# A change to a kernel

A Trainium2 kernel in Tile. Each change is traced through the code before it is run; then its result is given, and at the end why.

## The inputs

From the reference program:

~~~python
kernel_name = 'mk_adaln_ffn_d2_seqx_r4_bd91c2'
~~~

The reference program's inputs, by name, type and shape:

~~~text
x: float32 [128, 64, 1024]
cond_128: float32 [128, 128]
fside_S_0: float32 [64]
L0_cond_W0: float32 [128, 128]
L0_cond_b0: float32 [128]
L0_cond_W1: float32 [128, 128]
L0_cond_b1: float32 [128]
L0_cond_W2: float32 [128, 8]
L0_cond_b2: float32 [8]
L0_cond_weight: float32 [8, 64, 64, 1]
L0_cond_bias_k: float32 [8, 64]
L0_ffn_W_base: float32 [1024, 1024]
L0_ffn_b_base: float32 [1024]
L0_ffn_W_gate: float32 [8, 1024]
L0_ffn_W_thr: float32 [1, 1024]
L0_ffn_b_thr: float32 [1]
L0_ffn_A: float32 [8, 16, 1024]
L0_ffn_B: float32 [8, 1024, 16]
L1_cond_weight: float32 [64, 16, 9]
L1_cond_c_weight: float32 [64, 128]
L1_ffn_gate_w: float32 [8, 1024]
L1_ffn_base_w: float32 [1024, 1024]
L1_ffn_base_b: float32 [1024]
L1_ffn_lora_A: float32 [8, 16, 1024]
L1_ffn_lora_B: float32 [8, 1024, 16]
~~~

## The kernel

This version passes the check below.

~~~python
from contextlib import ExitStack
import concourse.bass as bass
import concourse.tile as tile
from concourse import mybir
from concourse.masks import make_identity
from concourse._compat import with_exitstack
F32 = mybir.dt.float32
FR = mybir.dt.float32r
U32 = mybir.dt.uint32
AF = mybir.ActivationFunctionType
ALU = mybir.AluOpType
AX = mybir.AxisListType
PSUM = bass.MemoryType.PSUM
DRAM = bass.MemoryType.DRAM
P = 128
H = 1024
KC = H // P
KH = KC // 2
NBLK = 64
NSUP = NBLK // 2
E = 8
ER = 128
NG = ER + 10
CUT = {
    "a": (290, ((NG, 0, 152), (0, 152, 442)), 0),
    "b": (292, ((0, 442, 732), (0, 732, H)), 580),
}
NR = 292
NCOL = 2 * 290 + 2 * 292
@with_exitstack
def two_layers(
    ctx: ExitStack,
    tc: tile.TileContext,
    x: bass.AP,
    chain: bass.AP,
    rows: bass.AP,
    mixwb: bass.AP,
    w0a: bass.AP,
    w0b: bass.AP,
    bias0: bass.AP,
    lb0: bass.AP,
    toep: bass.AP,
    w1a: bass.AP,
    w1b: bass.AP,
    bias1: bass.AP,
    lb1: bass.AP,
    out: bass.AP,
):
    nc = tc.nc
    const = ctx.enter_context(tc.tile_pool(name="const", bufs=1))
    dram = ctx.enter_context(tc.tile_pool(name="dram", bufs=1, space=DRAM))
    wa_pool = ctx.enter_context(tc.tile_pool(name="wa", bufs=1))
    xin = ctx.enter_context(tc.tile_pool(name="xin", bufs=2))
    half = ctx.enter_context(tc.tile_pool(name="half", bufs=1))
    small = ctx.enter_context(tc.tile_pool(name="small", bufs=2))
    res = ctx.enter_context(tc.tile_pool(name="res", bufs=2))
    ps_m = ctx.enter_context(tc.tile_pool(name="ps_m", bufs=2, space=PSUM))
    ps_c = ctx.enter_context(tc.tile_pool(name="ps_c", bufs=6, space=PSUM))
    def psm(name):
        return ps_m.tile([P, 512], F32, name=name, tag="m")
    def psc(name):
        return ps_c.tile([P, 512], F32, name=name, tag="c")
    start = tc.tile_pool(name="start", bufs=1)
    startup = start.__enter__()
    warm = startup.tile([P, 512], mybir.dt.bfloat16, name="warm")
    nc.vector.memset(warm, 0.0)
    hot = startup.tile([P, 1], F32, name="hot")
    nc.scalar.activation(hot, warm[:, 0:1], AF.Gelu)
    chain_sb = startup.tile([P, 3 * P + E + 64 + 2], F32, name="chain_sb")
    nc.sync.dma_start(out=chain_sb, in_=chain)
    mixwb_sb = startup.tile([P, 64 * 65], F32, name="mixwb_sb")
    nc.gpsimd.memset(mixwb_sb[:, 0 : 32 * 65], 0.0)
    nc.vector.memset(mixwb_sb[:, 32 * 65 :], 0.0)
    for q in range(4):
        nc.sync.dma_start(out=mixwb_sb[0:E, q * 1040 : (q + 1) * 1040], in_=mixwb[:, q * 1040 : (q + 1) * 1040])
    attT = startup.tile([P, P], F32, name="attT")
    nc.vector.memset(attT, 0.0)
    rows_sb = startup.tile([P, E + 64], F32, name="rows_sb")
    nc.scalar.dma_start(out=rows_sb, in_=rows[0 : E + 64].partition_broadcast(P))
    bthr_sb = const.tile([P, 1], F32, name="bthr_sb")
    nc.scalar.dma_start(out=bthr_sb, in_=rows[E + 64 :].partition_broadcast(P))
    cond_sb, cW0_sb, cW1_sb, cW2_sb, cwT_sb, cb0_sb, cb1_sb = (
        chain_sb[:, c0:c1]
        for c0, c1 in (
            (0, P), (P, 2 * P), (2 * P, 3 * P), (3 * P, 3 * P + E), (3 * P + E, 3 * P + E + 64),
            (3 * P + E + 64, 3 * P + E + 65), (3 * P + E + 65, 3 * P + E + 66),
        )
    )
    cb2_sb, fs_sb = rows_sb[:, 0:E], rows_sb[:, E : E + 64]
    mixw_sb, mixb_sb = mixwb_sb[:, 0 : 64 * 64], mixwb_sb[:, 64 * 64 :]
    ident = const.tile([P, P], F32, name="ident")
    make_identity(nc, ident)
    iota = const.tile([P, E], F32, name="iota")
    nc.gpsimd.iota(iota, pattern=[[1, E]], base=0, channel_multiplier=0, allow_small_or_imprecise_dtypes=True)
    diag = const.tile([P, 4, 2, P], F32, name="diag", tag="toep")
    nc.gpsimd.memset(diag, 0.0)
    nbthr = const.tile([P, 1], F32, name="nbthr")
    nc.vector.tensor_scalar_mul(nbthr, bthr_sb, -1.0)
    def xtile(name, slot):
        return xin.tile([P, 8 * (P + 1)], F32, name=name, tag=f"x{slot}")
    def load_x(i):
        t = xtile(f"x_{i}", i // 2 % 2)
        nc.sync.dma_start(out=t[:, 0:H], in_=x[i])
        return t[:, 0:H]
    def split(t, raw, c):
        nc.scalar.copy(t[:, 0, c], raw)
        nc.vector.tensor_sub(t[:, 1, c], raw, t[:, 0, c].bitcast(F32))
    class Weights:
        def __init__(self, src, layer, g):
            self.src, self.layer, self.g = src, layer, g
            self.n = CUT[g][0]
            self.w = {}
            self.raw = {}
        def __getitem__(self, p):
            return self.w[p]
        def alloc(self, pool):
            for p in range(1, 8):
                self.w[p] = pool.tile(
                    [P, 2, KH, self.n], FR, name=f"w{self.layer}{self.g}{p}", tag=f"w{self.g}{p}"
                )
        def load(self, k, *room):
            n, q0 = self.n, 0
            for r in room:
                q1 = min(q0 + r.shape[1] // n, 4)
                nc.sync.dma_start(
                    out=r[:, 0 : (q1 - q0) * n].rearrange("p (q c) -> p q c", c=n), in_=self.src[k][:, q0:q1]
                )
                for q in range(q0, q1):
                    self.raw[k, (1, 7, 3, 2)[q]] = r[:, (q - q0) * n : (q - q0 + 1) * n]
                q0 = q1
        def sums(self, k, room=None):
            r1, r2, r3, r7 = (self.raw[k, p] for p in (1, 2, 3, 7))
            if room is None:
                room = res.tile([P, NR], F32, name=f"ws{self.layer}{self.g}{k}", tag="c11", bufs=2)
            t2 = self.raw[k, 6] = room[:, 0 : self.n]
            self.raw[k, 5], self.raw[k, 4] = r1, r2
            return (
                lambda: nc.gpsimd.tensor_sub(r1, r7, r1),
                lambda: nc.gpsimd.tensor_sub(t2, r3, r1),
                lambda: nc.gpsimd.tensor_sub(r7, r3, r7),
                lambda: nc.gpsimd.tensor_sub(r2, r2, t2),
            )
        def split(self, p, k):
            split(self.w[p], self.raw[k, p], k)
        def work(self, k):
            t1, t2, t3, t4 = self.sums(k)
            self.split(1, k)
            self.split(2, k)
            t1()
            t2()
            self.split(3, k)
            t3()
            t4()
            for p in (5, 6, 7, 4):
                self.split(p, k)
    def lora(src, name):
        t = const.tile([P, 2, NCOL], FR, name=name, tag="lora")
        def fill():
            for n, _, off in CUT.values():
                for d in range(2):
                    c = slice(off + d * n, off + d * n + n)
                    r = res.tile([P, NR], F32, name=f"{name}_{off}_{d}", tag="c11", bufs=2)[:, 0:n]
                    nc.sync.dma_start(out=r, in_=src[:, c])
                    split(t, r, c)
        return t, fill
    def bias_row(src, name):
        t = const.tile([P, H], F32, name=name, tag="bias")
        nc.scalar.dma_start(out=t, in_=src.partition_broadcast(P))
        return t
    order = tc.manual_schedule()
    order.__enter__()
    def spin(name, n):
        t = psc(name)
        for _ in range(n):
            nc.tensor.matmul(t, lhsT=warm[:, 0:P], rhs=warm, start=True, stop=True)
    W0a = Weights(w0a, 0, "a")
    W0b = Weights(w0b, 0, "b")
    W1a = Weights(w1a, 1, "a")
    W1b = Weights(w1b, 1, "b")
    W0a.alloc(wa_pool)
    for k in range(KH):
        W0a.load(k, startup.tile([P, 4 * W0a.n], F32, name=f"st0a{k}"))
    xs = {t: load_x(t) for t in (1, 0)}
    queue = [(1, 0), (1, 1), (2, 0), (1, 2), (2, 1), (1, 3), (2, 2), (2, 3)]
    queue += [(p, k) for p in (3, 6, 7, 5, 4) for k in range(KH)]
    def fill(n):
        for _ in range(min(n, len(queue))):
            W0a.split(*queue.pop(0))
    sums0 = [W0a.sums(k, startup.tile([P, NR], F32, name=f"ts0a{k}")) for k in range(KH)]
    spin("spin0", 8)
    hid = psm("hid0")
    nc.tensor.matmul(hid[:, 0:P], lhsT=cW0_sb, rhs=cond_sb, start=True, stop=True)
    h1 = startup.tile([P, P], F32, name="h1")
    nc.scalar.activation(h1, hid[:, 0:P], AF.Gelu, bias=cb0_sb)
    spin("spin1", 1)
    hid = psm("hid1")
    nc.tensor.matmul(hid[:, 0:P], lhsT=cW1_sb, rhs=h1, start=True, stop=True)
    h2 = startup.tile([P, P], F32, name="h2")
    nc.scalar.activation(h2, hid[:, 0:P], AF.Gelu, bias=cb1_sb)
    nc.scalar.activation(hot, h2[:, 0:1], AF.Exp)
    spin("spin2", 1)
    lg_ps = psm("lg_ps")
    nc.tensor.matmul(lg_ps[:, 0:E], lhsT=h2, rhs=cW2_sb, start=True, stop=True)
    spin("spin3", 6)
    lg = startup.tile([P, E], F32, name="lg")
    nc.vector.tensor_add(lg, lg_ps[:, 0:E], cb2_sb)
    nmx = startup.tile([P, 1], F32, name="nmx0")
    nc.vector.tensor_reduce(nmx, lg, AX.X, ALU.max, negate=True)
    fill(1)
    att = startup.tile([P, E], F32, name="att")
    asum = startup.tile([P, 1], F32, name="asum")
    nc.scalar.activation(att, lg, AF.Exp, bias=nmx, accum_out=asum)
    arec = startup.tile([P, 1], F32, name="arec")
    nc.vector.reciprocal(arec, asum)
    nc.vector.tensor_scalar_mul(att, att, arec)
    fill(1)
    at_ps = psm("at_ps")
    nc.tensor.transpose(at_ps[0:E, 0:P], att, ident)
    nc.vector.tensor_copy(attT[0:E], at_ps[0:E, 0:P])
    spin("spin4", 2)
    ab_ps = psm("ab_ps")
    nc.tensor.matmul(ab_ps[:, 0:64], lhsT=attT, rhs=mixb_sb, start=True, stop=True)
    ab = startup.tile([P, 64], F32, name="ab")
    nc.vector.tensor_copy(ab, ab_ps[:, 0:64])
    aggb = dram.tile([NBLK, P], F32, name="aggb")
    nc.scalar.dma_start(out=aggb.rearrange("n (b o) -> (n b) o", b=2), in_=ab)
    fill(4)
    for k in range(KH):
        sums0[k][0]()
        sums0[k][1]()
    agg = startup.tile([P, 64, 64], F32, name="agg")
    av = agg.rearrange("b i o -> b (i o)")
    for q in range(8):
        mp = psc(f"mp_{q}")
        nc.tensor.matmul(mp, lhsT=attT, rhs=mixw_sb[:, q * 512 : (q + 1) * 512], start=True, stop=True)
        if q % 2:
            nc.vector.tensor_copy(av[:, q * 512 : (q + 1) * 512], mp)
        else:
            nc.scalar.copy(av[:, q * 512 : (q + 1) * 512], mp)
        if q % 2:
            fill((1, 1, 2, 2)[q // 2])
    cx_ps = psm("cx_ps")
    nc.tensor.matmul(cx_ps[:, 0:64], lhsT=cond_sb, rhs=cwT_sb, start=True, stop=True)
    spin("spin5", 8)
    cx = startup.tile([P, 64], F32, name="cx")
    nc.vector.tensor_add(cx, cx_ps[:, 0:64], fs_sb)
    ctxb = dram.tile([NBLK, P], F32, name="ctxb")
    for t in (1, 0):
        for b in range(2):
            nc.sync.dma_start(
                out=diag[64 * b : 64 * b + 64, t, 0, 64 * b : 64 * b + 64], in_=agg[2 * t + b : 2 * t + b + 1]
            )
    aggd = dram.tile([P, 64, 64], F32, name="aggd")
    nc.sync.dma_start(out=aggd, in_=agg)
    nc.scalar.dma_start(out=ctxb.rearrange("n (b o) -> (n b) o", b=2), in_=cx)
    for n in (2, 3):
        for k in range(KH):
            sums0[k][n]()
    fill(8)
    x1 = [dram.tile([P, KC, P], F32, name=f"x1_{i}", tag=f"x1_{i}") for i in range(NBLK)]
    SLOT = {"A21": "ta", "A22": "tb", "A12": "tb", "S1": "tc", "A11": "td"}
    class Tokens:
        def __init__(self, name):
            self.name = name
            self.op = {}
            self.t = {}
        def new(self, p):
            self.t[p] = half.tile([P, KH, P], F32, name=f"{p}_{self.name}", tag=SLOT[p])
        def parts(self, p):
            h = half.tile([P, KH, P], FR, name=f"h{p}_{self.name}", tag="h" + p)
            nc.scalar.copy(h, self.t[p])
            l = half.tile([P, KH, P], FR, name=f"l{p}_{self.name}", tag="l" + p)
            nc.vector.tensor_sub(l, self.t[p], h.bitcast(F32))
            self.op[p] = (h, l)
        def s1(self, eng=nc.gpsimd):
            self.new("S1")
            eng.tensor_add(self.t["S1"], self.t["A21"], self.t["A22"])
        def s2(self):
            self.t["S2"] = t = self.t["A11"]
            nc.vector.tensor_sub(t, self.t["S1"], t)
        def s3(self):
            self.t["S3"] = t = self.t["A21"]
            nc.vector.tensor_sub(t, self.t["A11"], t)
        def s4(self):
            self.t["S4"] = t = self.t["A12"]
            nc.vector.tensor_sub(t, t, self.t["S2"])
        def all(self, fill):
            self.block(0, 0)
            self.parts("A11")
            self.block(1, 0)
            self.block(1, 1)
            self.s1(nc.vector)
            self.parts("A22")
            self.s3()
            self.s2()
            self.parts("S2")
            self.block(0, 1)
            fill(4)
            self.parts("A12")
            fill(2)
            self.s4()
            self.parts("S3")
            fill(2)
            self.parts("S1")
            fill(2)
            self.parts("S4")
            fill(10)
            self.plus(1)
            self.plus(0)
    LEFT = {1: "A11", 2: "A12", 3: "S4", 4: "A22", 5: "S1", 6: "S2", 7: "S3"}
    def prod(p, ps, tok, w, n, first):
        h, l = tok.op[LEFT[p]]
        wt = w[p]
        for k in range(KH):
            for m, (lhs, rhs) in enumerate(((h, 0), (h, 1), (l, 0))):
                nc.tensor.matmul(
                    ps[:, 0:n], lhsT=lhs[:, k], rhs=wt[:, rhs, k],
                    start=first and k == 0 and m == 0, stop=k == KH - 1 and m == 2,
                    skip_group_check=not first,
                )
    class Nothing:
        def __getattr__(self, name):
            return lambda *_: None
    class Pair:
        def __init__(self, src, layer, Wa, Wb, B, gating):
            self.name = src.name
            self.src = src
            self.W, self.B = {"a": Wa, "b": Wb}, B
            self.gating = gating
            self.bank = {}
            self.r = {}
            self.hw = {}
        def prod(self, g, p):
            b = {1: "X", 2: "X", 6: "Y", 7: "Y", 5: "Z", 3: "Z", 4: "V"}[p]
            first = p in (1, 6, 5, 4)
            if first:
                self.bank[g + b] = psc(f"{g}{b}_{self.name}")
            prod(p, self.bank[g + b], self.src, self.W[g], CUT[g][0], first)
        def rtile(self, g, what, bufs=1):
            t = res.tile([P, NR], F32, name=f"{what}_{g}{self.name}", tag=what, bufs=bufs)
            self.r[g + what] = t
            return t[:, 0 : CUT[g][0]]
        def keep(self, g):
            nc.scalar.copy(self.rtile(g, "p1", 2), self.bank[g + "X"][:, 0 : CUT[g][0]])
        def part(self, g, what):
            n = CUT[g][0]
            nc.vector.tensor_add(self.rtile(g, what), self.bank[g + "Y"][:, 0:n], self.r[g + "p1"][:, 0:n])
            if what == "r1":
                self.add_resid(nc.gpsimd, self.r[g + "r1"], g, 0, 1)
        def both(self, g):
            n = CUT[g][0]
            p1 = self.r[g + "p1"]
            nc.vector.tensor_add(p1[:, 0:n], self.bank[g + "Z"][:, 0:n], p1[:, 0:n])
            self.add_resid(nc.gpsimd, self.r[g + "r2"], g, 1, 0)
            self.add_resid(nc.gpsimd, p1, g, 1, 1)
        def gate(self, t):
            nm = f"{self.name}_{t}"
            hw = small.tile([P, NG], F32, name=f"hw_{nm}", tag="hw", bufs=1)
            if t == 0:
                src = self.bank["aX"]
            else:
                src = hw
                nc.vector.tensor_add(src, self.bank["aV"][:, 0:NG], self.r["ar2"][:, 0:NG])
            w = self.gating(nm, src[:, ER:NG])
            nc.vector.tensor_mul(
                hw[:, 0:ER].rearrange("p (e r) -> p e r", e=E),
                src[:, 0:ER].rearrange("p (e r) -> p e r", e=E),
                w.unsqueeze(2).to_broadcast([P, E, 16]),
            )
            self.hw[t] = hw
        def turn(self, t):
            nm = f"{self.name}_{t}"
            tp = psm(f"tp_{nm}")
            nc.tensor.transpose(tp[:, 0:P], self.hw[t][:, 0:ER], ident)
            hh = small.tile([P, P], FR, name=f"hh_{nm}", tag="hh")
            hl = small.tile([P, P], FR, name=f"hl_{nm}", tag="hl")
            nc.scalar.copy(hh, tp[:, 0:P])
            nc.vector.tensor_sub(hl, tp[:, 0:P], hh.bitcast(F32))
            self.hw[t] = (hh, hl)
        def moe(self, g, b):
            t, d = {"X": (0, 0), "Z": (0, 1), "V": (1, 0), "Y": (1, 1)}[b]
            n, _, off = CUT[g]
            hh, hl = self.hw[t]
            c = slice(off + d * n, off + (d + 1) * n)
            bh, bl = self.B[:, 0, c], self.B[:, 1, c]
            for m, (lhs, rhs) in enumerate(((hh, bh), (hh, bl), (hl, bh))):
                nc.tensor.matmul(
                    self.bank[g + b][:, 0:n], lhsT=lhs, rhs=rhs, start=False, stop=m == 2,
                    skip_group_check=True,
                )
        def add_resid(self, eng, dst, g, t, d, other=None):
            o, c0, c1 = CUT[g][1][d]
            for v, a0, a1 in self.src.resid(t, c0, c1):
                dd = dst[:, o + a0 - c0 : o + a1 - c0]
                src = dd if other is None else other[:, o + a0 - c0 : o + a1 - c0]
                if len(v.shape) == 3:
                    dd = dd.rearrange("p (u v) -> p u v", u=v.shape[1])
                    src = src.rearrange("p (u v) -> p u v", u=v.shape[1])
                eng.tensor_add(dd, src, v)
        def done(self, g, b):
            t, d = {"X": (0, 0), "Z": (0, 1), "V": (1, 0), "Y": (1, 1)}[b]
            o, c0, c1 = CUT[g][1][d]
            m = o + c1 - c0
            if b == "X":
                self.rtile(g, "c11", 2)
                dst = self.r[g + "c11"]
                self.add_resid(nc.vector, dst, g, 0, 0, self.bank[g + "X"])
            else:
                dst = src = self.r[g + {"Z": "r1", "V": "r2", "Y": "p1"}[b]]
                if g + b == "bZ":
                    self.rtile(g, "c11", 2)
                    dst = self.r[g + "c11"]
                nc.vector.tensor_add(dst[:, o:m], self.bank[g + b][:, o:m], src[:, o:m])
            self.src.store(t, c0, c1, dst[:, o:m])
    def pieces(v, row, c0, c1):
        _, nrow, width = v.shape
        boxes = []
        c = c0
        while c < c1:
            u, a = row(c // width), c % width
            if a or c1 - c < width:
                m = min(width - a, c1 - c)
                boxes.append((v[:, u, a : a + m], c, c + m))
            else:
                k = 1
                while c + (k + 1) * width <= c1 and row(c // width + k) == u + k:
                    k += 1
                m = k * width
                boxes.append((v[:, u : u + k], c, c + m))
            c += m
        return boxes
    def gate0(nm, g):
        mx = small.tile([P, 1], F32, name=f"nm_{nm}", tag="nm")
        nc.vector.tensor_reduce(mx, g[:, 0:E], AX.X, ALU.max, negate=True)
        ex = small.tile([P, E], F32, name=f"ex_{nm}", tag="ex")
        es = small.tile([P, 1], F32, name=f"es_{nm}", tag="es")
        nc.scalar.activation(ex, g[:, 0:E], AF.Exp, bias=mx, accum_out=es)
        th = small.tile([P, 1], F32, name=f"th_{nm}", tag="th")
        nc.scalar.activation(th, g[:, E : E + 1], AF.Exp, bias=nbthr, scale=-1.0)
        nc.vector.tensor_scalar(th, th, 1.0, 8.0, ALU.add, ALU.mult)
        nc.vector.reciprocal(th, th)
        er = small.tile([P, 1], F32, name=f"er_{nm}", tag="er")
        nc.vector.reciprocal(er, es)
        ad = small.tile([P, E], F32, name=f"ad_{nm}", tag="ad")
        nc.vector.tensor_scalar(ad, ex, er, th, ALU.mult, ALU.subtract)
        nc.vector.tensor_scalar_max(ad, ad, 0.0)
        ws = small.tile([P, 1], F32, name=f"ws_{nm}", tag="ws")
        nc.vector.tensor_reduce(ws, ad, AX.X, ALU.add)
        wz = small.tile([P, 1], F32, name=f"wz_{nm}", tag="wz")
        nc.vector.scalar_tensor_tensor(wz, ws, 0.0, ws, ALU.is_equal, ALU.add)
        nc.vector.reciprocal(wz, wz)
        w = small.tile([P, E], F32, name=f"w_{nm}", tag="wt")
        nc.vector.tensor_scalar(w, ad, wz, 2.0, ALU.mult, ALU.mult)
        return w
    class Source0(Tokens):
        def __init__(self, j):
            super().__init__(f"a{j}")
            self.j = j
            self.x = {}
            self.ab = {}
        def loads(self, after=None):
            for t in (1, 0):
                i = 2 * self.j + t
                self.x[t] = load_x(i)
            self.mixing()
        def mixing(self):
            for t in (1, 0):
                i = 2 * self.j + t
                if i:
                    self.ab[t] = res.tile([P, P], F32, name=f"ab_{i}", tag="ab", bufs=1)
                else:
                    self.ab[t] = startup.tile([P, P], F32, name="ab_0")
                nc.scalar.dma_start(out=self.ab[t], in_=aggb[i].partition_broadcast(P))
                if self.j == 0:
                    continue
                dg = diag[:, 2 * (self.j % 2) + t, 0, :]
                for b in range(2):
                    nc.scalar.dma_start(out=dg[64 * b : 64 * b + 64, 64 * b : 64 * b + 64], in_=aggd[2 * i + b])
        def block(self, t, n):
            p = (("A11", "A12"), ("A21", "A22"))[t][n]
            self.new(p)
            m = psm(f"mx_{self.name}_{t}_{n}")
            xt = self.x[t]
            dg = diag[:, 2 * (self.j % 2) + t, 0, :]
            for q in range(KH):
                k = KH * n + q
                nc.tensor.matmul(
                    m[:, q * P : (q + 1) * P], lhsT=xt[:, k * P : (k + 1) * P], rhs=dg, start=True, stop=True
                )
            nc.vector.tensor_add(
                self.t[p],
                m.rearrange("p (k c) -> p k c", k=KH),
                self.ab[t].unsqueeze(1).to_broadcast([P, KH, P]),
            )
        def plus(self, t):
            nc.gpsimd.tensor_add(self.x[t], self.x[t], bias0_sb)
        def resid(self, t, c0, c1):
            return pieces(self.x[t].rearrange("p (t s) -> p s t", s=8), lambda u: (u + 4) % 8, c0, c1)
        def store(self, t, c0, c1, src):
            o = x1[2 * self.j + t].rearrange("p s t -> p (s t)")
            nc.sync.dma_start(out=o[:, c0:c1], in_=src)
        def residual(self):
            pass
    def gate1(nm, g):
        mx = small.tile([P, E], F32, name=f"mx_{nm}", tag="ex")
        nc.vector.max(mx, g[:, 0:E])
        ix = small.tile([P, E], U32, name=f"ix_{nm}", tag="ix")
        nc.vector.max_index(ix, mx, g[:, 0:E])
        df = small.tile([P, 1], F32, name=f"df_{nm}", tag="nm")
        nc.vector.tensor_sub(df, mx[:, 1:2], mx[:, 0:1])
        w2 = small.tile([P, 1], F32, name=f"w2_{nm}", tag="es")
        nc.scalar.activation(w2, df, AF.Exp)
        w1_ = small.tile([P, 1], F32, name=f"w1_{nm}", tag="th")
        nc.vector.tensor_scalar(w1_, w2, 1.0, 0.5, ALU.add, ALU.mult)
        nc.vector.reciprocal(w1_, w1_)
        nc.vector.tensor_mul(w2, w2, w1_)
        o1 = small.tile([P, E], F32, name=f"o1_{nm}", tag="ad")
        nc.vector.scalar_tensor_tensor(
            o1, iota, ix[:, 0:1], w1_.to_broadcast([P, E]), ALU.is_equal, ALU.mult
        )
        o2 = small.tile([P, E], F32, name=f"o2_{nm}", tag="ad2")
        nc.vector.scalar_tensor_tensor(
            o2, iota, ix[:, 1:2], w2.to_broadcast([P, E]), ALU.is_equal, ALU.mult
        )
        w = small.tile([P, E], F32, name=f"w_{nm}", tag="wt")
        nc.vector.tensor_add(w, o1, o2)
        return w
    class Source1(Tokens):
        def __init__(self, j):
            super().__init__(f"b{j}")
            self.j = j
            self.x = {}
            self.ab = {}
            self.r = {}
        def loads(self):
            for t in (1, 0):
                i = 2 * self.j + t
                xf = xtile(f"xc_{i}", 0)
                xc = xf.rearrange("p (s t) -> p s t", s=8)
                nc.gpsimd.memset(xc[0:64, :, 0:1], 0.0)
                nc.gpsimd.memset(xc[64:128, :, P : P + 1], 0.0)
                v = x1[i].rearrange("(g c) s t -> s c g t", c=16)
                for s in range(8):
                    o = 1 if s < 4 else 0
                    nc.sync.dma_start(out=xc[16 * s : 16 * s + 16, :, o : o + P], in_=v[s])
                self.x[t] = xc
                self.ab[t] = res.tile([P, P], F32, name=f"cb_{i}", tag="ab", bufs=1)
                nc.scalar.dma_start(out=self.ab[t], in_=ctxb[i].partition_broadcast(P))
        def plus(self, t):
            pass
        def residual(self):
            for t in (0, 1):
                i = 2 * self.j + t
                r = xtile(f"xr_{i}", 1)
                rv = r[:, 0:H].rearrange("p (s t) -> p s t", s=8)
                nc.sync.dma_start(out=rv[:, 4:8], in_=x1[i][:, 0:4])
                nc.sync.dma_start(out=rv[:, 0:4], in_=x1[i][:, 4:8])
                nc.gpsimd.tensor_add(r[:, 0:H], r[:, 0:H], bias1_sb)
                self.r[t] = r[:, 0:H]
        def block(self, t, n):
            lo_, hi_ = (("A11", "A12"), ("A21", "A22"))[t]
            if n == 0:
                self.new(lo_)
                self.new(hi_)
            m = psm(f"cv_{self.name}_{t}_{n}")
            xc = self.x[t]
            for g in range(4):
                for j in range(2):
                    nc.tensor.matmul(
                        m[:, g * P : (g + 1) * P],
                        lhsT=xc[:, 4 * n + g, j : j + P],
                        rhs=toep_sb[:, g, j, :],
                        start=j == 0,
                        stop=j == 1,
                    )
            mv = m.rearrange("p (g q o) -> p g q o", g=4, q=8)
            bv = self.ab[t][:, 64 * n : 64 * n + 64].rearrange("p (g o) -> p g o", g=4).unsqueeze(2)
            for q0, p in ((0, lo_), (KH, hi_)):
                nc.vector.tensor_add(
                    self.t[p][:, :, 64 * n : 64 * n + 64].rearrange("p q (g o) -> p g q o", g=4),
                    mv[:, :, q0 : q0 + KH],
                    bv.to_broadcast([P, 4, KH, 16]),
                )
        def resid(self, t, c0, c1):
            return pieces(self.r[t].rearrange("p (s t) -> p t s", s=8), lambda u: u, c0, c1)
        def store(self, t, c0, c1, src):
            nc.sync.dma_start(out=out[2 * self.j + t][:, c0:c1], in_=src)
    def run_pair(pr, nxt, early=(), late=()):
        early, late = list(early), list(late)
        def more(steps, n):
            for _ in range(min(n, len(steps))):
                steps.pop(0)()
        def A(p):
            pr.prod("a", p)
            more(early, 1)
        def B(p):
            pr.prod("b", p)
            more(late, 1)
        pr.src.residual()
        if not early:
            nxt.loads()
        ahead = not early
        A(1)
        pr.keep("a")
        A(6)
        pr.part("a", "r1")
        A(2)
        pr.gate(0)
        A(7)
        pr.part("a", "r2")
        A(5)
        pr.both("a")
        A(4)
        pr.turn(0)
        pr.gate(1)
        A(3)
        more(early, len(early))
        if not ahead:
            nxt.loads()
        for b in "XZ":
            pr.moe("a", b)
            pr.done("a", b)
        B(4)
        nxt.block(1, 0)
        nxt.block(1, 1)
        pr.turn(1)
        B(1)
        pr.keep("b")
        nxt.s1()
        nxt.parts("A22")
        for b in "VY":
            pr.moe("a", b)
            pr.done("a", b)
        B(6)
        pr.part("b", "r1")
        nxt.block(0, 0)
        nxt.block(0, 1)
        nxt.plus(1)
        B(2)
        nxt.parts("A11")
        nxt.s3()
        nxt.s2()
        B(7)
        pr.part("b", "r2")
        nxt.parts("S2")
        B(5)
        pr.both("b")
        nxt.plus(0)
        nxt.parts("A12")
        for b in "XV":
            pr.moe("b", b)
            pr.done("b", b)
        nxt.s4()
        B(3)
        nxt.parts("S3")
        for b in "YZ":
            pr.moe("b", b)
            pr.done("b", b)
        nxt.parts("S1")
        nxt.parts("S4")
        more(late, len(late))
    src = Source0(0)
    src.x = xs
    src.mixing()
    bias0_sb = bias_row(bias0, "bias0_sb")
    src.all(fill)
    order.__exit__(None, None, None)
    start.__exit__(None, None, None)
    wb_pool = ctx.enter_context(tc.tile_pool(name="wb", bufs=1))
    B0, fill0 = lora(lb0, "lora0")
    def second(W, slot):
        n = W.n
        big = []
        def load(k):
            t = half.tile([P, KH * P], F32, name=f"st{W.layer}b{k}", tag="t" + "cd"[k % 2])
            W.load(k, big[k % 2][:, 0 : 3 * n], t[:, 0:n])
        def first():
            W.alloc(wb_pool)
            big.extend(xtile(f"st{W.layer}{i}", slot) for i in range(2))
            load(0)
            load(1)
        def step(k):
            W.work(k)
            if k + 2 < KH:
                load(k + 2)
        return [first] + [lambda k=k: step(k) for k in range(KH)]
    def next_a():
        W = W1a
        def load(h):
            t = wb_pool.tile([P, 2, KH * W0b.n], F32, name=f"st_w{h}", tag=("wb4", "wb1")[h])
            for i in range(2):
                W.load(2 * h + i, t[:, i, 0 : 4 * W.n])
        def first():
            W.alloc(wa_pool)
            load(0)
        return [first, lambda: load(1)] + [lambda k=k: W.work(k) for k in range(KH)]
    for j in range(NSUP):
        last = j == NSUP - 1
        if last:
            toep_sb = const.tile([P, 4, 2, P], F32, name="toep_sb", tag="toep")
            nc.sync.dma_start(out=toep_sb, in_=toep)
        nxt = Source1(0) if last else Source0(j + 1)
        run_pair(
            Pair(src, 0, W0a, W0b, B0, gate0), nxt,
            early=() if j else second(W0b, 1) + [fill0],
            late=next_a() if last else (),
        )
        src = nxt
    bias1_sb = bias_row(bias1, "bias1_sb")
    B1, fill1 = lora(lb1, "lora1")
    for j in range(NSUP):
        nxt = Source1(j + 1) if j + 1 < NSUP else Nothing()
        run_pair(
            Pair(src, 1, W1a, W1b, B1, gate1), nxt, early=() if j else [fill1] + second(W1b, 0)
        )
        src = nxt
    print("FREE", tile.free_sbuf_bytes_per_partition(tc))
def _layout(a):
    import numpy as np
    f = {k: np.asarray(v) for k, v in a.items()}
    perm = np.arange(H).reshape(P, 8)[:, [4, 5, 6, 7, 0, 1, 2, 3]].T.reshape(-1)
    major = np.arange(H).reshape(P, 8).T.reshape(-1)
    def weights(base, low, gates, order, rows):
        bt = base.T[:, order]
        head = np.zeros((H, NG), np.float32)
        head[:, 0:ER] = low.reshape(ER, H).T
        n = ER
        for g in gates:
            head[:, n : n + g.shape[0]] = g.T
            n += g.shape[0]
        res = []
        for g in "ab":
            n, halves, _ = CUT[g]
            q = np.zeros((2, 2, P, KH, n), np.float32)
            for d, (o, c0, c1) in enumerate(halves):
                w = np.zeros((H, n), np.float32)
                if o:
                    w[:, 0:o] = head
                w[:, o : o + c1 - c0] = bt[:, c0:c1]
                q[:, d] = rows(w)
            res.append(q.reshape(4, P, KH, n)[[0, 1, 3, 2]].transpose(2, 1, 0, 3))
        return res
    def lora(b, order):
        bt = b.transpose(0, 2, 1).reshape(ER, H)[:, order]
        res = np.zeros((ER, NCOL), np.float32)
        for n, halves, off in CUT.values():
            for d, (o, c0, c1) in enumerate(halves):
                res[:, off + d * n + o : off + d * n + o + c1 - c0] = bt[:, c0:c1]
        return res
    w0 = weights(
        f["L0_ffn_W_base"], f["L0_ffn_A"], [f["L0_ffn_W_gate"], f["L0_ffn_W_thr"]], perm,
        lambda w: w.reshape(2, KH, P, -1).transpose(0, 2, 1, 3),
    )
    ident = np.arange(H)
    w1 = weights(
        f["L1_ffn_base_w"], f["L1_ffn_lora_A"], [f["L1_ffn_gate_w"]], ident,
        lambda w: w.reshape(P, 2, KH, -1).transpose(1, 0, 2, 3),
    )
    mw = f["L0_cond_weight"][..., 0]
    cw = f["L1_cond_weight"].reshape(4, 16, 16, 9)
    toep = np.zeros((8, 16, 4, 2, 8, 16), np.float32)
    for s in range(8):
        for j in range(2):
            for p in range(8):
                k = 8 * j + s - p
                if 0 <= k <= 8:
                    toep[s, :, :, j, p, :] = cw[:, :, :, k].transpose(2, 0, 1)
    d = {
        "x": f["x"].reshape(NBLK, P, H),
        "chain": np.concatenate(
            [
                f["cond_128"].T, f["L0_cond_W0"], f["L0_cond_W1"], f["L0_cond_W2"], f["L1_cond_c_weight"].T,
                f["L0_cond_b0"].reshape(P, 1), f["L0_cond_b1"].reshape(P, 1),
            ],
            axis=1,
        ),
        "rows": np.concatenate([f["L0_cond_b2"], f["fside_S_0"], f["L0_ffn_b_thr"]]),
        "mixwb": np.concatenate([mw.transpose(0, 2, 1).reshape(E, 64 * 64), f["L0_cond_bias_k"]], axis=1),
        "w0a": w0[0],
        "w0b": w0[1],
        "bias0": f["L0_ffn_b_base"],
        "lb0": lora(f["L0_ffn_B"], perm),
        "toep": toep.reshape(P, 4, 2, P),
        "w1a": w1[0],
        "w1b": w1[1],
        "bias1": f["L1_ffn_base_b"][major],
        "lb1": lora(f["L1_ffn_lora_B"], ident),
    }
    return {k: np.ascontiguousarray(v) for k, v in d.items()}
def kernel(**inputs):
    import concourse.bacc as bacc
    from concourse.bass_utils import run_bass_kernel_spmd as run
    nc = bacc.Bacc("TRN2", target_bir_lowering=False, num_devices=1)
    arrays, args = {}, []
    for name, a in _layout(inputs).items():
        arrays[f"in_{name}"] = a
        args.append(nc.dram_tensor(f"in_{name}", a.shape, mybir.dt.from_np(a.dtype), kind="ExternalInput").ap())
    args.append(nc.dram_tensor("out_0", (NBLK, P, H), F32, kind="ExternalOutput").ap())
    with tile.TileContext(nc) as tc:
        two_layers(tc, *args)
    r = run(nc, [arrays], core_ids=[0])
    return r.results[0]["out_0"].reshape(P, 64, H)
~~~

## The check

Each version is built for the chip and then run in the instruction-level simulator with its race detector on. The run must end, and the outputs must be finite and agree with the reference within bounds. A version can fail by a data race, a semaphore race, a deadlock, NaN or inf, wrong values, a read of memory that it has not written, or a refusal by the build. The simulator fills memory that was never written with NaN and refuses most reads of bytes that still belong to an earlier tile. Tile gives a tile its slot at its first write; tiles of one tag take their slots in the order in which the code first writes them, while other ready work may be reordered; a deadlock over slots is found when the kernel is built. The race detector takes semaphore waits and drains, with what follows from them, as order. Queue order serves between TensorE's matmuls and transposes, except in the row-tile case below; on another engine it does not order a compute instruction's write after an earlier compute instruction's read, whatever the distance. It also counts as data races, when nothing orders them, two engines on one PSUM bank and 32-partition quadrant, reads included; two matmuls from different row tiles of one tiling mode into one bank and quadrant; and two Pool instructions in which different Q7 cores both read or both write the same 16 partitions, the cores being counted from each operand's start partition. A wait on an engine's compute instruction covers its earlier compute instructions. Most reads of SBUF or PSUM bytes last written under another tensor's name are refused, padding included.

## Change 1, to the kernel above

~~~diff
--- before.py
+++ after.py
@@ -700,7 +700,8 @@
             toep_sb = const.tile([P, 4, 2, P], F32, name="toep_sb", tag="toep")
             nc.sync.dma_start(out=toep_sb, in_=toep)
         nxt = Source1(0) if last else Source0(j + 1)
-        run_pair(
+        with tc.manual_schedule():
+          run_pair(
             Pair(src, 0, W0a, W0b, B0, gate0), nxt,
             early=() if j else second(W0b, 1) + [fill0],
             late=next_a() if last else (),
@@ -710,7 +711,8 @@
     B1, fill1 = lora(lb1, "lora1")
     for j in range(NSUP):
         nxt = Source1(j + 1) if j + 1 < NSUP else Nothing()
-        run_pair(
+        with tc.manual_schedule():
+          run_pair(
             Pair(src, 1, W1a, W1b, B1, gate1), nxt, early=() if j else [fill1] + second(W1b, 0)
         )
         src = nxt
~~~

### Trace

1. The diff has two hunks.
 - Hunk 1 wraps the layer 0 `run_pair(...)` call in `with tc.manual_schedule():`, for 32 trips. No operand, shape or tag changes; the order in which the body's instructions may issue does.
 - Hunk 2 does the same for layer 1, again 32 trips. `src = nxt` stays outside the `with` in both.

2. Syntax: can the uneven indent break the parse? `run_pair(` is the only statement in each `with`, and its closing parenthesis sits inside an open bracket, where indentation is ignored. It parses. `order` was exited before the loop, so contexts do not nest.

3. What does the context change? Before, only the startup ran under it, and in the loops a write blocked on a slot could be passed by other ready work. Under a manual schedule the code order stands for each engine. A tile whose slot frees only after a later instruction then holds up everything behind it on its queue. So the question for each tag is whether the old tile's last access precedes the new tile's first write in the code.

4. PSUM tag "c", 6 slots. A(1), A(6), A(5), A(4) open aX, aY, aZ, aV. `for b in "XZ"` finishes aX and aZ. B(4) and B(1) open bV and bX, `"VY"` finishes aV and aY, and B(6) and B(5) open bY and bZ. At most six are live, and each reuse follows its last read. Tag "m", 2 slots: every `turn` and `block` evacuates its own tile at once. Both fit code order.

5. `half` tags, one slot each. A22 in `tb` is last read by `nxt.parts("A22")`, before `nxt.block(0, 0)` and `(0, 1)` write A12 there. `hA22` is rewritten after B(4), `hA11` after B(1), `hS2` after B(6), `hA12` after B(2), `hS3` after B(7), `hS1` and `hS4` after B(3). All sit after their last product.

6. Staging: `step(k)` runs `W.work(k)` and then `load(k + 2)`, so `tc`, `td` and the `big` tiles are read before being refilled. Tag `x` has two slots for two tiles per pair, and the previous pair on that slot has ended. These close.

7. Tag "ab", in `mixing`: `self.ab[t] = res.tile([P, P], F32, name=f"ab_{i}", tag="ab", bufs=1)`, in `for t in (1, 0)`. One slot, two tiles. For Source0(1), ab_3 is written by a DMA on `nc.scalar`, then its diag DMAs, then the ab_2 DMA. ab_2 needs the slot that ab_3 holds, and ab_3 is last read by `self.ab[t].unsqueeze(1)` in `nxt.block(1, 1)`, later in the code. Startup avoids this: for i = 0 it takes `startup.tile([P, P], F32, name="ab_0")`, a slot of its own.

8. Is it a cycle at j = 0? `early` is non-empty, so `nxt.loads()` comes after A(3). The scalar queue stops at the ab_2 DMA. `block(1, 0)` and `block(1, 1)` need x, diag and ab for t = 1, all issued earlier, plus PE and VectorE work whose ScalarE inputs (`keep`, `turn(0)`, `gate`) already issued. By queues alone this trip could get through; an allocator walking the code as one list would already be stuck.

9. Trip j = 1: `early=()`, so `nxt.loads()` runs before A(1).
 - ScalarE stops at the DMA for ab_4, which waits for ab_5's release by `nxt.block(1, 1)`.
 - `pr.keep("a")`, a `nc.scalar.copy`, stands behind it on that queue.
 - `pr.part("a", "r1")` on VectorE reads `self.r[g + "p1"]`, written by that `keep`, so VectorE stops.
 - The adds of `nxt.block(1, 0)` and `(1, 1)` stand behind it on VectorE.

 They never run, ab_5 is never released, and the DMA never issues. The loop is closed whichever way the other engines run. The Trainium skill's PSUM page gives the ScalarE and VectorE queues as strict FIFO, so neither steps over its stalled head.

10. Hunk 2 and the middle trips repeat this: Source1.loads uses `name=f"cb_{i}", tag="ab", bufs=1` for t = 1 and 0, before `keep("a")` whenever `early` is empty. The last layer 1 trip has `Nothing()`, so no loads.

11. Weighing: no access loses its semaphore and no operand changes, so races, values and space are not touched first. The single "ab" slot asked for twice before its first read is certain by j = 1 on every in-order schedule. The forecast is a slot deadlock, expected while the kernel is built.

Verdict before the run: it deadlocks (chance of passing: 4 in 100).

### Result

The version deadlocked.

~~~text
DeadlockException: Deadlock detected!
Tile toep_sb_12590 (needed by I-12591, InstDMACopy from kernel.py::701) is waiting for a slot of tag 'toep' of pool 'const' (bufs=1); all of that tag's slots are held by diag_110.
Tile bias1_sb_13101 (needed by I-13102, InstDMACopy from kernel.py::168) is waiting for a slot of tag 'bias' of pool 'const' (bufs=1); all of that tag's slots are held by bias0_sb_362.
Tile x_7_1340 (needed by I-1341, InstDMACopy from kernel.py::103) is waiting for a slot of tag 'x1' of pool 'xin' (bufs=2); all of that tag's slots are held by x_2_722, x_3_720.
Tile ab_4_960 (needed by I-961, InstDMACopy from kernel.py::473) is waiting for a slot of tag 'ab' of pool 'res' (bufs=1); all of that tag's slots are held by ab_5_956.
Tile x_9_1728 (needed by I-1729, InstDMACopy from kernel.py::103) is waiting for a slot of tag 'x0' of pool 'xin' (bufs=2); all of that tag's slots are held by x_4_954, x_5_952.
If the tiles on a line above must be live at the same time, raise bufs= for their tag or give some of them another tag.
  line 801, in kernel: with tile.TileContext(nc) as tc:
~~~

## Trying a fix

Steps 7 and 9 found it: `ab_4` (I-961, kernel.py::473) waits for the one `ab` slot that `ab_5` holds. Each `t = 0` tile needs its first write in code after `nxt.block(1, 1)`; step 10's `cb_` tiles need the same. `bufs=2` would need another 512 bytes.

~~~diff
--- before.py
+++ after.py
@@ -464,12 +464,16 @@
                 self.x[t] = load_x(i)
             self.mixing()
+        def bias(self, t):
+            i = 2 * self.j + t
+            if i:
+                self.ab[t] = res.tile([P, P], F32, name=f"ab_{i}", tag="ab", bufs=1)
+            else:
+                self.ab[t] = startup.tile([P, P], F32, name="ab_0")
+            nc.scalar.dma_start(out=self.ab[t], in_=aggb[i].partition_broadcast(P))
         def mixing(self):
             for t in (1, 0):
                 i = 2 * self.j + t
-                if i:
-                    self.ab[t] = res.tile([P, P], F32, name=f"ab_{i}", tag="ab", bufs=1)
-                else:
-                    self.ab[t] = startup.tile([P, P], F32, name="ab_0")
-                nc.scalar.dma_start(out=self.ab[t], in_=aggb[i].partition_broadcast(P))
+                if t or self.j == 0:
+                    self.bias(t)
                 if self.j == 0:
                     continue
@@ -545,6 +549,9 @@
                     nc.sync.dma_start(out=xc[16 * s : 16 * s + 16, :, o : o + P], in_=v[s])
                 self.x[t] = xc
-                self.ab[t] = res.tile([P, P], F32, name=f"cb_{i}", tag="ab", bufs=1)
-                nc.scalar.dma_start(out=self.ab[t], in_=ctxb[i].partition_broadcast(P))
+            self.bias(1)
+        def bias(self, t):
+            i = 2 * self.j + t
+            self.ab[t] = res.tile([P, P], F32, name=f"cb_{i}", tag="ab", bufs=1)
+            nc.scalar.dma_start(out=self.ab[t], in_=ctxb[i].partition_broadcast(P))
         def plus(self, t):
             pass
@@ -629,4 +636,5 @@
         nxt.s1()
         nxt.parts("A22")
+        nxt.bias(0)
         for b in "VY":
             pr.moe("a", b)
~~~

Every `t = 0` tile of tag `ab` is now first written after `nxt.block(1, 1)` has read its predecessor and before `nxt.block(0, 0)` needs it. The startup keeps `ab_0`, and `Nothing` accepts the extra call. No pool grows. The other tags, recounted in code order (`x0`, `x1`, `hw`, `c11`, `p1`, the PSUM banks), free their slots in time. The remaining risk is a slot cycle across the edge of a manual block, such as `toep` or `bias`. Chance of passing: 85 in 100.

The patched version passed the check.

The run confirms that moving the `t = 0` loads behind `nxt.parts("A22")` clears the deadlock under both manual schedules, and that no second slot cycle was hidden; the patched version was not run on a chip. It cures the fault and keeps both hunks of the change. It gives up issuing the `t = 0` `ab` load together with `nxt.loads()`. The `Source0` and `Source1` edits were run only together. The statement above that each `t = 0` tile needs its first write after `nxt.block(1, 1)` is too strict: `ab_2` in trip j = 0 had its first write earlier in the code and still got its slot.

## Why change 1 failed

Under `tc.manual_schedule()` each engine keeps code order, which the result bears out though no printed line states it. A first write that waits for a slot then holds back everything behind it on its engine. The build deadlocks where the old tile's last read depends, directly or through other engines, on something so held back, and no other slot of the tag can come free. Here the DMA into `ab_4` held back `keep`, and through `part` the adds of `nxt.block(1, 1)` that had to release `ab_5`. In the passing kernel the same code order was harmless: outside the manual schedule, ready work could pass the waiting DMA.

On a chip. The build stops while the instructions are being ordered, so no program exists and nothing reaches a chip.

The trace in hindsight. Step 9 decided it, with `keep`, `part` and `block` closing the loop. Step 8 left j = 0 open as "could get through"; the message settles it: ab_5, written in trip j = 1, holds the one `ab` slot, so ab_3 and ab_2 of trip j = 0 had both been released. Step 3's question, whether the old tile's last access precedes the new tile's first write in the code, is therefore enough to clear a tag but stricter than needed to condemn one. Step 4's "At most six are live" is a loose bound: recounted, four are live at once. Step 3's reading of the manual schedule rests on unprinted builder behaviour, and the page behind step 9's strict FIFO describes the engines' queues, not the build's ordering; the result agrees with both. The patched version leaves the `ab` DMAs on ScalarE's queue and passes, so a later place in the code order is enough. That does not clear the queue of a part in the fault: the loop closes because `keep` stands behind the DMA on it.

To carry over. When a block is put under `manual_schedule`, check for each tag whose slots are reused whether the old tile's last read stands in the code before the new tile's first write. Where it does not, follow what queues behind that write on its engine: it is a deadlock if the old tile's last read depends on any of it and no other slot of the tag can come free.
